# A change to a kernel

A Trainium2 kernel in Tile for eight cores. Each change is traced through the code before it is run; then its result is given, and at the end why.

## The inputs

From the reference program:

~~~python
kernel_name = 'mk_adj_preln_d4_adj_r2_e48ccd'
~~~

The reference program's inputs, by name, type and shape, before any split over the cores:

~~~text
x: bfloat16 [4096, 128]
adj: bfloat16 [4096, 4096]
L0_gnn_W_in: bfloat16 [128, 128]
L0_gnn_W_out: bfloat16 [128, 128]
L2_gnn_weight: bfloat16 [256, 128]
L3_gnn_W: bfloat16 [128, 128]
L3_gnn_b: bfloat16 [128]
~~~

## The kernel

This version passes the check below.

~~~python
from concourse import mybir
from concourse.masks import make_identity
BF = mybir.dt.bfloat16
F32 = mybir.dt.float32
ALU = mybir.AluOpType
ACT = mybir.ActivationFunctionType
CORES = ("core_a", "core_b", "hbm")
G = [list(range(8))]
EPS = 1e-5
def input_shard_spec():
    return {"x": (CORES, None), "adj": (CORES, None)}
def kernel(tc, ins, outs):
    nc = tc.nc
    x, adj, out = ins["x"], ins["adj"], outs[0]
    from contextlib import ExitStack
    with ExitStack() as ctx:
        sb = ctx.enter_context(tc.sbuf_pool(name="sb", bufs=1))
        wk = ctx.enter_context(tc.sbuf_pool(name="wk", bufs=3))
        ps = ctx.enter_context(tc.psum_pool(name="ps", bufs=1))
        A0 = [sb.tile([128, 512], BF, name=f"A0_{b}") for b in range(4)]
        A = [None] + [sb.tile([128, 4, 512], BF, name=f"A{s}") for s in range(1, 8)]
        AT = [sb.tile([128, 2, 512], BF, name=f"AT{j}") for j in range(16)]
        xs = sb.tile([128, 4, 128], BF, name="xs")
        wio = sb.tile([128, 256], BF, name="wio")
        wa = sb.tile([128, 128], BF, name="wa")
        wb = sb.tile([128, 128], BF, name="wb")
        w3 = sb.tile([128, 128], BF, name="w3")
        b3 = sb.tile([128, 128], BF, name="b3")
        ones = sb.tile([128, 128], BF, name="ones")
        ftp = [sb.tile([128, 2, 128], BF, name=f"ftp{h}") for h in range(2)]
        ident = sb.tile([128, 128], BF, name="ident")
        ctx.enter_context(tc.manual_schedule(engines={mybir.EngineType.PE, mybir.EngineType.DVE, mybir.EngineType.Activation, mybir.EngineType.SP, mybir.EngineType.Pool}))
        nc.scalar.preload_act_table(ACT.Sqrt)
        make_identity(nc, ident[:])
        nc.sync.dma_start(out=xs[:], in_=x.rearrange("(p b) f -> p b f", b=4))
        av = adj.rearrange("(p b) j -> p b j", b=4)
        for b in range(4):
            nc.sync.dma_start(out=A0[b][:], in_=av[:, b, 0:512])
            if b == 1:
                nc.sync.dma_start(out=wio[:, 0:128], in_=ins["L0_gnn_W_in"][:, :])
                nc.sync.dma_start(out=wio[:, 128:256], in_=ins["L0_gnn_W_out"][:, :])
        for s in range(1, 8):
            nc.sync.dma_start(out=A[s][:], in_=av[:, :, s * 512:(s + 1) * 512])
        nc.sync.dma_start(out=wa[:], in_=ins["L2_gnn_weight"][0:128, :])
        nc.sync.dma_start(out=wb[:], in_=ins["L2_gnn_weight"][128:256, :])
        nc.sync.dma_start(out=w3[:], in_=ins["L3_gnn_W"][:, :])
        nc.gpsimd.memset(b3[:], 0.0)
        nc.sync.dma_start(out=b3[0:1, :], in_=ins["L3_gnn_b"][None, :])
        nc.gpsimd.memset(ones[:], 1.0)
        for h in range(2):
            nc.gpsimd.memset(ftp[h][:], 0.0)
        warm = sb.tile([128, 512], BF, name="warm")
        nc.vector.memset(warm[:], 0.0)
        def bank(tag, bufs, shape=(128, 512), dt=F32):
            return ps.tile(list(shape), dt, name=tag, tag=tag, bufs=bufs)
        def keep_warm(n, cols=512):
            dump = bank("misc", 2)
            for _ in range(n):
                nc.tensor.matmul(dump[:, 0:cols], warm[:, 0:128], warm[:, 0:cols], start=True, stop=True)
        keep_warm(5)
        gall = sb.tile([128, 8, 516], BF, name="gall")
        rs0 = [sb.tile([128, 8, 258], BF, name=f"rs0_{h}") for h in range(2)]
        rs1 = [sb.tile([128, 8, 128], BF, name=f"rs1_{c}") for c in range(4)]
        h2a = [sb.tile([128, 8, 128], BF, name=f"h2a_{c}") for c in range(4)]
        h3a = [sb.tile([128, 8, 128], BF, name=f"h3a_{c}") for c in range(4)]
        x1a = [sb.tile([128, 8, 128], BF, name=f"x1a_{c}") for c in range(4)]
        fin = [sb.tile([128, 8, 256], BF, name=f"fin_{c}") for c in range(5)]
        bufs = [gall, *rs0, *rs1, *h2a, *h3a, *x1a, *fin]
        nsem = len(bufs)
        gi = sb.tile([128, 4, 129], BF, name="gi")
        go = sb.tile([128, 4, 129], BF, name="go")
        snd0 = [sb.tile([128, 8, 2, 129], BF, name=f"snd0_{h}") for h in range(2)]
        snd1 = [sb.tile([128, 8, 128], BF, name=f"snd1_{c}") for c in range(4)]
        h1 = [sb.tile([128, 128], BF, name=f"h1_{b}") for b in range(4)]
        h2 = [sb.tile([128, 128], BF, name=f"h2_{c}") for c in range(4)]
        h2T = [sb.tile([128, 128], BF, name=f"h2T_{c}") for c in range(4)]
        h3 = [sb.tile([128, 128], BF, name=f"h3_{c}") for c in range(4)]
        x1s = [sb.tile([128, 128], BF, name=f"x1s_{c}") for c in range(4)]
        xo = [sb.tile([128, 2, 128], BF, name=f"xo_{c}") for c in range(5)]
        xp = [sb.tile([128, 128], F32, name=f"xp_{b}") for b in range(4)]
        x1 = [sb.tile([128, 128], F32, name=f"x1_{b}") for b in range(4)]
        x2 = [sb.tile([128, 128], F32, name=f"x2_{b}") for b in range(4)]
        x3p = [sb.tile([128, 2, 128], F32, name=f"x3_{h}") for h in range(2)]
        x3 = [x3p[b // 2][:, b % 2, :] for b in range(4)]
        eps = sb.tile([128, 1], F32, name="eps")
        nc.vector.memset(eps[:], EPS)
        def layernorm_relu(dst, src):
            st = wk.tile([128, 6], F32, name="st", bufs=4)
            mv = wk.tile([128, 2], F32, name="mv", bufs=4)
            rstd = wk.tile([128, 1], F32, name="rstd", bufs=4)
            r = wk.tile([128, 128], F32, name="r", bufs=4)
            def variance():
                nc.vector.bn_aggr(mv[:], st[:])
                nc.scalar.activation(rstd[:], mv[:, 1:2], ACT.Sqrt, bias=eps[:])
            return [lambda: nc.vector.bn_stats(st[:], src),
                    variance,
                    lambda: nc.vector.tensor_scalar(r[:], src, mv[:, 0:1], 0.0, ALU.subtract, ALU.max),
                    lambda: nc.vector.reciprocal(rstd[:], rstd[:]),
                    lambda: nc.vector.tensor_scalar(dst, r[:], rstd[:], None, ALU.mult)]
        def weave(first, second=(), lag=0):
            first, second = list(first), list(second)
            for i in range(max(len(first), lag + len(second))):
                if i < len(first):
                    first[i]()
                if 0 <= i - lag < len(second):
                    second[i - lag]()
        h0 = sb.tile([128, 4, 128], BF, name="h0")
        h0T = sb.tile([128, 4, 128], BF, name="h0T")
        nc.vector.memset(gi[:, :, 128:129], 1.0)
        nc.vector.memset(go[:, :, 128:129], 1.0)
        st0 = wk.tile([128, 4, 6], F32, name="st0", bufs=1)
        mv0 = wk.tile([128, 4, 2], F32, name="mv0", bufs=1)
        rs = wk.tile([128, 4], F32, name="rs", bufs=1)
        nm = wk.tile([128, 2], F32, name="nm", bufs=1)
        r0 = wk.tile([128, 2, 128], F32, name="r0", bufs=1)
        for b in range(4):
            nc.vector.bn_stats(st0[:, b, :], xs[:, b, :])
        for b in range(4):
            nc.vector.bn_aggr(mv0[:, b, :], st0[:, b, :])
        nc.scalar.activation(rs[:], mv0[:, :, 1:2].rearrange("p b o -> p (b o)"), ACT.Sqrt, bias=eps[:])
        for b in range(2):
            nc.vector.tensor_scalar(r0[:, b, :], xs[:, b, :], mv0[:, b, 0:1], 0.0, ALU.subtract, ALU.max)
        nc.vector.reciprocal(rs[:], rs[:])
        nc.vector.scalar_tensor_tensor(nm[:], mv0[:, 2:4, 0:1].rearrange("p b o -> p (b o)"), -1.0, rs[:, 2:4], ALU.mult, ALU.mult)
        for b in range(2):
            nc.vector.tensor_scalar(h0[:, b, :], r0[:, b, :], rs[:, b:b + 1], None, ALU.mult)
        for b in range(2, 4):
            nc.scalar.activation(h0[:, b, :], xs[:, b, :], ACT.Relu, bias=nm[:, b - 2:b - 1], scale=rs[:, b:b + 1])
        def tile_of(s, bq, b):
            return A[s][:, b, bq:512:4] if s else A0[b][:, bq:512:4]
        def project(h):
            pt = bank("misc", 2, (128, 256), BF)
            for k in range(2):
                nc.tensor.transpose(pt[:, k * 128:(k + 1) * 128], h0[:, 2 * h + k, :], ident[:])
            nc.vector.tensor_copy(h0T[:, 2 * h:2 * h + 2, :], pt[:].rearrange("p (b f) -> p b f", b=2))
        def project2(h):
            pg = bank("med", 2)
            for k in range(2):
                nc.tensor.matmul(pg[:, k * 256:(k + 1) * 256], h0T[:, 2 * h + k, :], wio[:], start=True, stop=True)
            v = pg[:].rearrange("p (k w f) -> p k w f", k=2, w=2)
            nc.vector.tensor_copy(go[:, 2 * h:2 * h + 2, 0:128], v[:, :, 1, :])
            nc.scalar.copy(gi[:, 2 * h:2 * h + 2, 0:128], v[:, :, 0, :])
        with tc.collective(replica_groups=G, shared_outs=[t[:] for t in bufs], sems=nsem) as cc:
            sem = dict(zip([id(t) for t in bufs], cc.sems))
            def bcast(dst, src, part=slice(0, 128), **how):
                inc = cc.remote_dma_broadcast_einops(dst[part, :, :], src, remote_sem=sem[id(dst)], **how)
                cc.wait_inc(sem[id(dst)], inc, acquire=[dst[:]])
            AG = dict(repeat="R p f -> S p R f")
            A2A = dict(rearrange="R p S f -> S p R f")
            def partials(s, hb):
                pc = bank("med", 2, (128, 2, 129))
                for bb in range(2):
                    for b in range(4):
                        nc.tensor.matmul(pc[:, bb, :], tile_of(s, 2 * hb + bb, b), go[:, b, :], start=b == 0, stop=b == 3)
                if s == 7 and hb == 1:
                    nc.scalar.copy(snd0[hb][:, s, :, :], pc[:])
                else:
                    nc.vector.tensor_copy(snd0[hb][:, s, :, :], pc[:])
            def transposes(s, hb, eng):
                tp = bank("big", 4, (128, 2, 512), BF)
                for bb in range(2):
                    for b in range(4):
                        nc.tensor.transpose(tp[:, bb, b * 128:(b + 1) * 128], tile_of(s, 2 * hb + bb, b), ident[:])
                if eng == "v":
                    nc.vector.tensor_copy(AT[2 * s + hb][:], tp[:])
                else:
                    nc.scalar.copy(AT[2 * s + hb][:], tp[:])
            tp0 = [bank("big", 4, (128, 2, 512), BF) for _ in range(2)]
            for b in range(4):
                for bq in range(4):
                    nc.tensor.transpose(tp0[bq // 2][:, bq % 2, b * 128:(b + 1) * 128], tile_of(0, bq, b), ident[:])
            project(0)
            project(1)
            project2(0)
            project2(1)
            for hb in range(2):
                nc.scalar.copy(AT[hb][:], tp0[hb][:])
            transposes(1, 0, "s")
            transposes(1, 1, "s")
            bcast(gall, gi[:].rearrange("p b f -> p (b f)"), **AG)
            for s in range(8):
                if s > 5:
                    transposes(2, s - 6, "s")
                for hb in range(2):
                    partials(s, hb)
            for hb in range(2):
                bcast(rs0[hb], snd0[hb][:].rearrange("p s b f -> p s (b f)"), **A2A)
            def at(j, lo, hi):
                return AT[j // 2][:, j % 2, lo:hi]
            rsum = sb.tile([128, 4, 129], F32, name="rsum")
            d0 = sb.tile([128, 4], F32, name="d0")
            inv0 = sb.tile([128, 4], F32, name="inv0")
            inv1 = sb.tile([128, 4], F32, name="inv1")
            z = sb.tile([128, 4], F32, name="z")
            def l0_sum(h):
                t4 = wk.tile([128, 4, 258], BF, name="t4", bufs=2)
                t2 = wk.tile([128, 2, 258], BF, name="t2", bufs=2)
                nc.vector.tensor_add(t4[:], rs0[h][:, 0:4, :], rs0[h][:, 4:8, :])
                nc.vector.tensor_add(t2[:], t4[:, 0:2, :], t4[:, 2:4, :])
                nc.vector.tensor_add(rsum[:, 2 * h:2 * h + 2, :].rearrange("p b f -> p (b f)"), t2[:, 0, :], t2[:, 1, :])
            def l1_degrees():
                degc = rsum[:, :, 128:129].rearrange("p b o -> p (b o)")
                nc.gpsimd.tensor_scalar(z[:], degc, 0.0, None, ALU.is_equal)
                nc.gpsimd.tensor_add(inv1[:], degc, z[:])
                nc.vector.reciprocal(inv1[:], inv1[:])
                nc.gpsimd.tensor_scalar(z[:], z[:], -1.0, 1.0, ALU.mult, ALU.add)
                nc.gpsimd.tensor_mul(inv1[:], inv1[:], z[:])
            for i in range(10):
                transposes(3 + i // 2, i % 2, "s" if i % 2 else "v")
                if i == 6:
                    l0_sum(0)
            l0_sum(1)
            degc = rsum[:, :, 128:129].rearrange("p b o -> p (b o)")
            nc.vector.scalar_tensor_tensor(d0[:], degc, 0.0, degc, ALU.is_le, ALU.max)
            nc.vector.reciprocal(inv0[:], d0[:])
            nc.vector.scalar_tensor_tensor(xp[0][:], rsum[:, 0, 0:128], inv0[:, 0:1], xs[:, 0, :], ALU.mult, ALU.add)
            for b in range(1, 4):
                nc.gpsimd.tensor_scalar(xp[b][:], rsum[:, b, 0:128], inv0[:, b:b + 1], None, ALU.mult)
                nc.gpsimd.tensor_add(xp[b][:], xp[b][:], xs[:, b, :])
            acc = []
            rd = [wk.tile([128, 1], F32, name="rd", bufs=4) for _ in range(4)]
            rd1 = [wk.tile([128, 1], F32, name="rd1", bufs=4) for _ in range(4)]
            for b in range(4):
                acc.append(bank("big", 4, (128, 129)) if b < 2 else bank("med", 2, (128, 129)))
                for j in range(32):
                    nc.tensor.matmul(acc[b][:], at(j, b * 128, (b + 1) * 128), gall[:, j // 4, (j % 4) * 129:(j % 4 + 1) * 129],
                                     start=j == 0, stop=j == 31)
            def row_degree(b):
                deg = acc[b][:, 128:129]
                return [lambda: nc.vector.tensor_scalar(rd1[b][:], deg, 0.0, None, ALU.is_le),
                        lambda: nc.vector.scalar_tensor_tensor(rd[b][:], deg, 1.0, rd1[b][:], ALU.mult, ALU.max),
                        lambda: nc.vector.reciprocal(rd[b][:], rd[b][:])]
            for f in row_degree(0):
                f()
            for b in range(4):
                nc.vector.scalar_tensor_tensor(x1[b][:], acc[b][:, 0:128], rd[b][:], xp[b][:], ALU.mult, ALU.add)
                weave(layernorm_relu(h1[b][:], x1[b][:]), row_degree(b + 1) if b < 3 else (), 1)
            l1_degrees()
            def l1_mm(pbs, c, b):
                for s in range(8):
                    nc.tensor.matmul(pbs[s // 4][:, s % 4 * 128:(s % 4 + 1) * 128], tile_of(s, c, b), h1[b][:],
                                     start=b == 0 and s % 4 == 0, stop=b == 3, skip_group_check=True)
            def l1_send(pbs, c):
                for hs in range(2):
                    dst = snd1[c][:, hs * 4:hs * 4 + 4, :]
                    src = pbs[hs][:].rearrange("p (s f) -> p s f", s=4)
                    if hs == 0 and c != 2:
                        nc.vector.tensor_copy(dst, src)
                    else:
                        nc.scalar.copy(dst, src)
                bcast(rs1[c], snd1[c][:], **A2A)
            def l1_sum(c):
                sm = bank("misc", 2, (128, 128))
                for r in range(8):
                    nc.tensor.matmul(sm[:], ident[:], rs1[c][:, r, :], start=r == 0, stop=r == 7)
                return [lambda: nc.vector.scalar_tensor_tensor(x2[c][:], sm[:], inv1[:, c:c + 1], x1[c][:], ALU.mult, ALU.add),
                        *layernorm_relu(h2[c][:], x2[c][:]),
                        lambda: bcast(h2a[c], h2[c][:], **AG)]
            def l1_sum_vector(c):
                u4 = wk.tile([128, 4, 128], BF, name="u4", bufs=1)
                u2 = wk.tile([128, 2, 128], BF, name="u2", bufs=1)
                u1 = wk.tile([128, 128], F32, name="u1", bufs=1)
                return [lambda: nc.vector.tensor_add(u4[:], rs1[c][:, 0:4, :], rs1[c][:, 4:8, :]),
                        lambda: nc.vector.tensor_add(u2[:], u4[:, 0:2, :], u4[:, 2:4, :]),
                        lambda: nc.vector.tensor_add(u1[:], u2[:, 0, :], u2[:, 1, :]),
                        lambda: nc.vector.scalar_tensor_tensor(x2[c][:], u1[:], inv1[:, c:c + 1], x1[c][:], ALU.mult, ALU.add),
                        *layernorm_relu(h2[c][:], x2[c][:]),
                        lambda: bcast(h2a[c], h2[c][:], **AG)]
            def l2_own(c):
                tr = bank("med", 2, (128, 128), BF)
                nc.tensor.transpose(tr[:], h2[c][:], ident[:])
                nc.scalar.copy(h2T[c][:], tr[:])
            ROWS = [(128, slice(0, 128), slice(b, b + 1)) for b in range(4)]
            class Pass:
                def __init__(self, src, pieces, evac):
                    self.pieces = pieces
                    self.F = [bank("big", 4, (128, bs.stop - bs.start, w)) for w, _, bs in pieces]
                    self.done = [0] * len(pieces)
                    self.src = src
                    self.evac = evac
                    self.ft = [None] * len(pieces)
                def run(self, i, *cs):
                    w, rows, bs = self.pieces[i]
                    for c in cs:
                        for r in range(8):
                            j = 4 * r + c
                            rhs = AT[j // 2][:, j % 2, :].rearrange("q (b p) -> q b p", b=4)[:, bs, rows]
                            nc.tensor.matmul(self.F[i][:], self.src[c][:, r, :], rhs,
                                             start=self.done[i] == 0, stop=self.done[i] == 31)
                            self.done[i] += 1
                    if self.done[i] == 32 and w < 128:
                        self.ft[i] = ftp[bs.start // 2]
                        nc.vector.tensor_copy(self.ft[i][:, :, rows], self.F[i][:])
                    elif self.done[i] == 32:
                        self.ft[i] = wk.tile([128, bs.stop - bs.start, w], BF, name=f"ft{w}_{bs.stop - bs.start}", bufs=4)
                        if self.evac == "s":
                            nc.scalar.copy(self.ft[i][:], self.F[i][:])
                        elif self.evac == "g":
                            nc.gpsimd.tensor_copy(self.ft[i][:], self.F[i][:])
                        else:
                            nc.vector.tensor_copy(self.ft[i][:], self.F[i][:])
            pbs = {c: [bank("big", 4) for _ in range(2)] for c in range(2)}
            for b in range(3):
                for c in range(2):
                    l1_mm(pbs[c], c, b)
            for c in range(2):
                l1_mm(pbs[c], c, 3)
                l1_send(pbs[c], c)
            pb2 = [bank("big", 4) for _ in range(2)]
            for b in range(4):
                l1_mm(pb2, 2, b)
            l1_send(pb2, 2)
            weave(l1_sum_vector(0))
            pb3 = [bank("big", 4) for _ in range(2)]
            for b in range(2):
                l1_mm(pb3, 3, b)
            sum1 = l1_sum(1)
            for b in range(2, 4):
                l1_mm(pb3, 3, b)
            l1_send(pb3, 3)
            sum2 = l1_sum(2)
            weave(sum1, sum2, 3)
            l2 = Pass(h2a, ROWS, "s")
            l2_pn = {}
            def l2_mm(b):
                l2_pn[b] = bank("med", 2, (128, 128))
                nc.tensor.matmul(l2_pn[b][:], h2T[b][:], wa[:], start=True, stop=False)
                nc.tensor.matmul(l2_pn[b][:], l2.ft[b][:, 0, :], wb[:], start=False, stop=True)
            def l2_post(b):
                return [lambda: nc.vector.tensor_add(x3[b], l2_pn[b][:], x2[b][:]),
                        *layernorm_relu(h3[b][:], x3[b]),
                        lambda: bcast(h3a[b], h3[b][:], **AG)]
            l2.run(0, 0)
            l2.run(1, 0)
            weave(l1_sum(3))
            l2.run(2, 0)
            l2_own(0)
            l2.run(3, 0)
            l2.run(0, 1)
            l2_own(1)
            l2.run(1, 1)
            l2.run(2, 1)
            l2_own(2)
            l2.run(3, 1)
            l2.run(0, 2)
            l2_own(3)
            l2.run(0, 3)
            l2.run(1, 2)
            l2_mm(0)
            l2.run(1, 3)
            l2.run(2, 2)
            l2_mm(1)
            weave(l2_post(0), l2_post(1), 4)
            l2.run(2, 3)
            l2.run(3, 2)
            l2.run(3, 3)
            l2_mm(2)
            l3 = Pass(h3a, ROWS, "v")
            l3.run(0, 0)
            l2_mm(3)
            weave(l2_post(2), l2_post(3), 4)
            nc.scalar.preload_act_table(ACT.Silu)
            def l3_mm(pn, ft):
                nc.tensor.matmul(pn, ones[:], b3[:], start=True, stop=False)
                nc.tensor.matmul(pn, ft, w3[:], start=False, stop=True)
            def l3a_out(b):
                pn = bank("med", 2, (128, 128))
                l3_mm(pn[:], l3.ft[b][:, 0, :])
                nc.scalar.activation(x1s[b][:], pn[:], ACT.Silu)
                bcast(x1a[b], x1s[b][:], **AG)
            l3.run(1, 0)
            l3.run(0, 1)
            l3.run(1, 1)
            l3.run(2, 0, 1)
            l3.run(0, 2)
            l3.run(1, 2)
            l3.run(0, 3)
            l3.run(1, 3)
            l3a_out(0)
            l3.run(2, 2)
            l3a_out(1)
            l3.run(2, 3)
            l3.run(3, 0)
            l3a_out(2)
            l3.run(3, 1, 2, 3)
            cuts = [(0, 0, 64), (0, 64, 128), (2, 0, 64), (2, 64, 96), (2, 96, 128)]
            l4 = Pass(x1a, [(hi - lo, slice(lo, hi), slice(b, b + 2)) for b, lo, hi in cuts], "v")
            l4.run(0, 0)
            l3a_out(3)
            def l3b_out(i):
                w, rows, bs = l4.pieces[i]
                pn = bank("med", 2, (128, 2, 128))
                sl = wk.tile([128, 2, 128], F32, name="sl")
                for k in range(2):
                    l3_mm(pn[:, k, :], l4.ft[i][:, k, :])
                nc.scalar.activation(sl[rows, :, :], pn[rows, :, :], ACT.Silu)
                nc.vector.tensor_add(xo[i][rows, :, :], sl[rows, :, :], x3p[bs.start // 2][rows, :, :])
                bcast(fin[i], xo[i][rows, :, :].rearrange("p k f -> p (k f)"), part=rows, **AG)
            def store(i):
                w, rows, bs = l4.pieces[i]
                nc.sync.dma_start(out=out.rearrange("(r p b) f -> p r b f", r=8, b=4)[rows, :, bs, :],
                                  in_=fin[i][rows, :, :].rearrange("p r (b f) -> p r b f", b=2))
            l4.run(1, 0)
            for c in range(1, 3):
                for i in range(2):
                    l4.run(i, c)
            l4.run(0, 3)
            l4.run(1, 3)
            l4.run(2, 0)
            l3b_out(0)
            store(0)
            l4.run(2, 1)
            l3b_out(1)
            store(1)
            l4.run(2, 2, 3)
            l4.run(3, 0)
            l4.run(3, 1)
            l3b_out(2)
            l4.run(3, 2, 3)
            l4.run(4, 0)
            l4.run(4, 1)
            l3b_out(3)
            store(3)
            store(2)
            l4.run(4, 2, 3)
            l3b_out(4)
            store(4)
~~~

## The check

Each version is built for the chip and then run in the instruction-level simulator with its race detector on. The run must end, and the outputs must be finite and agree with the reference within bounds. A version can fail by a data race, a semaphore race, a deadlock, NaN or inf, wrong values, a read of memory that it has not written, or a refusal by the build. The simulator fills memory that was never written with NaN and refuses most reads of bytes that still belong to an earlier tile. Tile gives a tile its slot at its first write; tiles of one tag take their slots in the order in which the code first writes them, while other ready work may be reordered; a deadlock over slots is found when the kernel is built.

## Change 1, to the kernel above

~~~diff
--- before.py
+++ after.py
@@ -19,7 +19,9 @@
         ps = ctx.enter_context(tc.psum_pool(name="ps", bufs=1))
         A0 = [sb.tile([128, 512], BF, name=f"A0_{b}") for b in range(4)]
         A = [None] + [sb.tile([128, 4, 512], BF, name=f"A{s}") for s in range(1, 8)]
-        AT = [sb.tile([128, 2, 512], BF, name=f"AT{j}") for j in range(16)]
+        AT = [sb.tile([128, 2, 512], BF, name=f"AT{j}") for j in range(14)]
+        S7 = sb.tile([128, 16, 128], BF, name="S7")
+        AT7 = sb.tile([128, 2, 512, 2], BF, name="BT")
         xs = sb.tile([128, 4, 128], BF, name="xs")
         wio = sb.tile([128, 256], BF, name="wio")
         wa = sb.tile([128, 128], BF, name="wa")
@@ -41,6 +43,7 @@
                 nc.sync.dma_start(out=wio[:, 128:256], in_=ins["L0_gnn_W_out"][:, :])
         for s in range(1, 8):
             nc.sync.dma_start(out=A[s][:], in_=av[:, :, s * 512:(s + 1) * 512])
+        nc.sync.dma_start(out=S7[:], in_=adj.rearrange("(a g) (s k r) -> s k a g r", g=16, s=8, k=4)[7])
         nc.sync.dma_start(out=wa[:], in_=ins["L2_gnn_weight"][0:128, :])
         nc.sync.dma_start(out=wb[:], in_=ins["L2_gnn_weight"][128:256, :])
         nc.sync.dma_start(out=w3[:], in_=ins["L3_gnn_W"][:, :])
@@ -185,8 +188,12 @@
                     partials(s, hb)
             for hb in range(2):
                 bcast(rs0[hb], snd0[hb][:].rearrange("p s b f -> p s (b f)"), **A2A)
-            def at(j, lo, hi):
-                return AT[j // 2][:, j % 2, lo:hi]
+            def at(j):
+                return AT[j // 2][:, j % 2, :] if j < 28 else AT7[:, j // 2 - 14, :, j % 2]
+            def transposes7(h):
+                i = S7[:].rearrange("p g r -> p (g r)").bitcast(F32).rearrange("p (g c h) -> p h g c", g=16, h=2)[:, h]
+                o = AT7[:, h].rearrange("p n w -> p (n w)").bitcast(F32).rearrange("p (b a k) -> p k b a", b=4, k=4)
+                nc.vector.transpose(o, i)
             rsum = sb.tile([128, 4, 129], F32, name="rsum")
             d0 = sb.tile([128, 4], F32, name="d0")
             inv0 = sb.tile([128, 4], F32, name="inv0")
@@ -195,9 +202,9 @@
             def l0_sum(h):
                 t4 = wk.tile([128, 4, 258], BF, name="t4", bufs=2)
                 t2 = wk.tile([128, 2, 258], BF, name="t2", bufs=2)
-                nc.vector.tensor_add(t4[:], rs0[h][:, 0:4, :], rs0[h][:, 4:8, :])
-                nc.vector.tensor_add(t2[:], t4[:, 0:2, :], t4[:, 2:4, :])
-                nc.vector.tensor_add(rsum[:, 2 * h:2 * h + 2, :].rearrange("p b f -> p (b f)"), t2[:, 0, :], t2[:, 1, :])
+                return [lambda: nc.vector.tensor_add(t4[:], rs0[h][:, 0:4, :], rs0[h][:, 4:8, :]),
+                        lambda: nc.vector.tensor_add(t2[:], t4[:, 0:2, :], t4[:, 2:4, :]),
+                        lambda: nc.vector.tensor_add(rsum[:, 2 * h:2 * h + 2, :].rearrange("p b f -> p (b f)"), t2[:, 0, :], t2[:, 1, :])]
             def l1_degrees():
                 degc = rsum[:, :, 128:129].rearrange("p b o -> p (b o)")
                 nc.gpsimd.tensor_scalar(z[:], degc, 0.0, None, ALU.is_equal)
@@ -205,16 +212,15 @@
                 nc.vector.reciprocal(inv1[:], inv1[:])
                 nc.gpsimd.tensor_scalar(z[:], z[:], -1.0, 1.0, ALU.mult, ALU.add)
                 nc.gpsimd.tensor_mul(inv1[:], inv1[:], z[:])
-            for i in range(10):
+            for i in range(8):
                 transposes(3 + i // 2, i % 2, "s" if i % 2 else "v")
-                if i == 6:
-                    l0_sum(0)
-            l0_sum(1)
-            degc = rsum[:, :, 128:129].rearrange("p b o -> p (b o)")
-            nc.vector.scalar_tensor_tensor(d0[:], degc, 0.0, degc, ALU.is_le, ALU.max)
-            nc.vector.reciprocal(inv0[:], d0[:])
-            nc.vector.scalar_tensor_tensor(xp[0][:], rsum[:, 0, 0:128], inv0[:, 0:1], xs[:, 0, :], ALU.mult, ALU.add)
-            for b in range(1, 4):
+                if i in (2, 4):
+                    transposes7(i // 2 - 1)
+            def l0_degrees(h):
+                degc = rsum[:, 2 * h:2 * h + 2, 128:129].rearrange("p b o -> p (b o)")
+                return [lambda: nc.vector.scalar_tensor_tensor(d0[:, 2 * h:2 * h + 2], degc, 0.0, degc, ALU.is_le, ALU.max),
+                        lambda: nc.vector.reciprocal(inv0[:, 2 * h:2 * h + 2], d0[:, 2 * h:2 * h + 2])]
+            def l0_x(b):
                 nc.gpsimd.tensor_scalar(xp[b][:], rsum[:, b, 0:128], inv0[:, b:b + 1], None, ALU.mult)
                 nc.gpsimd.tensor_add(xp[b][:], xp[b][:], xs[:, b, :])
             acc = []
@@ -223,18 +229,23 @@
             for b in range(4):
                 acc.append(bank("big", 4, (128, 129)) if b < 2 else bank("med", 2, (128, 129)))
                 for j in range(32):
-                    nc.tensor.matmul(acc[b][:], at(j, b * 128, (b + 1) * 128), gall[:, j // 4, (j % 4) * 129:(j % 4 + 1) * 129],
+                    nc.tensor.matmul(acc[b][:], at(j)[:, b * 128:(b + 1) * 128], gall[:, j // 4, (j % 4) * 129:(j % 4 + 1) * 129],
                                      start=j == 0, stop=j == 31)
             def row_degree(b):
                 deg = acc[b][:, 128:129]
                 return [lambda: nc.vector.tensor_scalar(rd1[b][:], deg, 0.0, None, ALU.is_le),
                         lambda: nc.vector.scalar_tensor_tensor(rd[b][:], deg, 1.0, rd1[b][:], ALU.mult, ALU.max),
                         lambda: nc.vector.reciprocal(rd[b][:], rd[b][:])]
-            for f in row_degree(0):
-                f()
+            weave(row_degree(0))
+            weave(l0_sum(0) + l0_degrees(0))
+            nc.vector.scalar_tensor_tensor(xp[0][:], rsum[:, 0, 0:128], inv0[:, 0:1], xs[:, 0, :], ALU.mult, ALU.add)
+            l0_x(1)
             for b in range(4):
                 nc.vector.scalar_tensor_tensor(x1[b][:], acc[b][:, 0:128], rd[b][:], xp[b][:], ALU.mult, ALU.add)
-                weave(layernorm_relu(h1[b][:], x1[b][:]), row_degree(b + 1) if b < 3 else (), 1)
+                second = row_degree(b + 1) if b < 3 else []
+                if b == 0:
+                    second = l0_sum(1) + l0_degrees(1) + [lambda: l0_x(2), lambda: l0_x(3)] + second
+                weave(layernorm_relu(h1[b][:], x1[b][:]), second, 1)
             l1_degrees()
             def l1_mm(pbs, c, b):
                 for s in range(8):
@@ -284,7 +295,7 @@
                     for c in cs:
                         for r in range(8):
                             j = 4 * r + c
-                            rhs = AT[j // 2][:, j % 2, :].rearrange("q (b p) -> q b p", b=4)[:, bs, rows]
+                            rhs = at(j).rearrange("q (b p) -> q b p", b=4)[:, bs, rows]
                             nc.tensor.matmul(self.F[i][:], self.src[c][:, r, :], rhs,
                                              start=self.done[i] == 0, stop=self.done[i] == 31)
                             self.done[i] += 1
@@ -420,8 +431,8 @@
             l4.run(4, 0)
             l4.run(4, 1)
             l3b_out(3)
+            store(2)
             store(3)
-            store(2)
             l4.run(4, 2, 3)
             l3b_out(4)
             store(4)
~~~

### Trace

1. Hunks in order.
 - `AT` drops from 16 tiles to 14; new `S7` [128,16,128] and `AT7` [128,2,512,2], both BF.
 - One new SP load fills `S7` from `adj`, queued between `A[7]` and `wa`.
 - `at(j)` returns all 512 columns, from `AT7` for j ≥ 28. `transposes7(h)` is a new DVE transpose through F32 views.
 - `l0_sum` returns a list. The transpose loop runs 8 trips, with `transposes7` at i = 2 and 4.
 - `l0_degrees(h)` and `l0_x(b)` replace the whole-width degree code, and the sums move after the `acc` matmuls.
 - `Pass.run` uses `at(j)`. `store(2)` and `store(3)` swap.

2. Space, bytes per partition. The change removes 2×2048 and adds 16·128·2 = 4096 plus 2·512·2·2 = 4096, so it grows by 4096. The large parts: A0 and A 32768, AT 28672, S7 and AT7 8192, inputs, weights and warm 5120, gall and rs0 16512, rs1/h2a/h3a/x1a 32768, fin 20480, gi/go 2064, snd0 and snd1 16448, the h1..x1s group 5120, xo 2560, xp/x1/x2/x3p 8192, h0/h0T 2048, rsum and small ones about 2150. That is about 183100. Pool `wk` adds about 16300 (t4 4128, t2 2064, sl 3072, r 2048, the rest small). Total about 199400. The Trainium skill's SBUF page gives about 208 KiB usable, 212992 bytes, so roughly 13 KB remain.

3. What must `at(28..31)` hold? From `tile_of(s, bq, b)` = `A[s][:, b, bq:512:4]`, the old AT put on partition m, column b·128+p, the value adj[4p+b, 512s+4m+bq]. For s = 7, j = 28+bq. `AT7[:, j // 2 - 14, :, j % 2]` gives h = 0,0,1,1 and w = 0,1,0,1, so bq = 2h+w. Needed: AT7[m, h, 128b+p, w] = adj[4p+b, 3584+4m+2h+w].

4. What does the load put in `S7`? `"(a g) (s k r) -> s k a g r"` with g=16, s=8, k=4 gives a=32, r=128. Index 7 leaves [4,32,16,128]. Partition 32k+a, free (g,r), holds adj[16a+g, 3584+128k+r]. Sizes: 4·32 = 128 partitions, 16·128 elements.

5. The source has four dims and `S7[:]` three. Is that a mis-address? The destination as written keeps its 128 partitions in dim 0, so it does not itself step partitions in a later dim, which is the case the skill's DMA page warns of. That page also reports DMAs whose two sides had their dims split differently, for DRAM to DRAM. How the builder matches the shapes is not printed; element order and count agree. Each run is 256 bytes and 2048 runs are far below 65,535 per engine, even with k = 4. No cast: the other `adj` loads go to BF tiles on the same queue.

6. Input of the transpose. 2048 BF elements become 1024 words; `(g c h)` with g=16, h=2 gives c=32. Word 64g+2c+h covers r = 4c+2h+w. So `i` is [128,16,32], 16 blocks of 32 words in each 32-partition quadrant. The skill's VectorE page says the DVE transposes 32×32 blocks independently. Block g in quadrant k, element (a,c), goes to partition 32k+c, position a of output block g.

7. Output. `AT7[:, h]` is 1024 BF, 512 words; `(b a k)` with b=4, k=4 gives a=32, word n = 128b+4a+k'. Iterated as k', b, a, block g = 4k'+b. The value's row is 16a+4k'+b = 4(4a+k')+b, so p = 4a+k' and n = 128b+p. The column is 3584+128k+4c+2h+w with m = 32k+c, giving 3584+4m+2h+w. First block g=0: k'=0, b=0. Middle g=6: k'=1, b=2. Last g=15: k'=3, b=3, a=31 gives n = 384+124+3 = 511. All match step 3, and every word of both halves is written exactly once.

8. Legality of `nc.vector.transpose(o, i)`: SBUF to SBUF, 4-byte views with aligned starts, at most three free dims. `o` is [128,4,4,32] against [128,16,32]; free counts are both 512 and the innermost run is 32 on both sides. Whether the builder compares shapes literally is not printed. Could a pair with a zero upper BF become a subnormal and be lost? A transpose has no arithmetic, but the skill does not say whether this instruction keeps subnormals; it does report fp32 subnormals passing through the DVE adder on bit patterns.

9. Readers of `AT7`. The `acc` stationary slice `at(j)[:, b * 128:(b + 1) * 128]` steps 2 elements; `partials` already feeds step-4 stationary slices. `Pass.run` rearranges 512 columns into 4×128 with step 2. Both are in program order after i=2 and i=4 wrote h=0 and h=1, and the overlap of the same tile gives the edge. Remaining `AT` indexes: loop i=0..7 writes AT[6]..AT[13] (s = 3..6); AT[0..5] come from `tp0`, s=1 and s=2. j=27 reads AT[13]. Nothing reads AT[14].

10. PSUM tag `big`: two fewer tiles, each still evacuated by DVE or ACT, then `acc[0]`, `acc[1]`, then four `pbs`. Could `pbs` wait for ever? They need slots from the last `tp` tiles and from `acc[0]`, `acc[1]`, freed by `x1[0]`, `x1[1]` on DVE. Those need `xp[0]`, `xp[1]`, `rd`, `rs0`, and no later PE work. `rs0` is sent before the loop on every core. No cycle.

11. Moved sums. `weave(row_degree(0))`, then `l0_sum(0) + l0_degrees(0)` writes rsum[:,0:2] and inv0[:,0:2]; `xp[0]` reads column 0 and `l0_x(1)` column 1. At b=0 the weave's second list has 3+2+2+3 = 10 entries with lag 1, so 11 trips: `l0_sum(1)` on trips 1..3, degrees on 4..5, `l0_x(2)`, `l0_x(3)` on 6..7, `row_degree(1)` on 8..10. x1[1] follows with rd[1] ready; x1[2], x1[3] read xp[2], xp[3] across Pool to DVE, tracked dependencies. `l1_degrees` reads all four degree columns after both halves. Closures bind h and b as parameters or literals. t4 and t2 have two slots for two calls.

12. `store(2)` now precedes `store(3)` on SP. `fin[2]` was broadcast before `fin[3]`, each with its own semaphore, and both target distinct row ranges. No increment changed.

13. Weighing: indices, slots, order and space all close. The riskiest new access is the F32-view transpose into `AT7`; `"p (b a k) -> p k b a"` closes it, since it restores n = 128b+p. What remains is a possible refusal over unequal dims in the `S7` load or the transpose, which no printed line establishes. The forecast is a pass.

Verdict before the run: it passes the check (chance of passing: 82 in 100).

### Result

The version passed the check.

## Why change 1 passed

A near version deadlocked:

~~~text
concourse.bass_interp.DeadlockException: Deadlock detected!
Tile AT7_129 (needed by I-559, InstStreamTranspose from kernel.py::196) is waiting for a slot of tag 'AT7' (without tag= or offset=, a tile's tag is its name) of pool 'sb' (bufs=1); all of that tag's slots are held by AT7_121.
If the tiles on a line above must be live at the same time, raise bufs= for their tag or give some of them another tag.
Core 0, ins I-579, InstTensorCopy from kernel.py::168 deadlocked waiting for instruction I-559, InstStreamTranspose from kernel.py::196 to start in instruction I-579
[cut]
~~~

From that version to this one:

~~~diff
--- before.py
+++ after.py
@@ -22,5 +22,5 @@
         AT = [sb.tile([128, 2, 512], BF, name=f"AT{j}") for j in range(14)]
         S7 = sb.tile([128, 16, 128], BF, name="S7")
-        AT7 = sb.tile([128, 2, 512, 2], BF, name="AT7")
+        AT7 = sb.tile([128, 2, 512, 2], BF, name="BT")
         xs = sb.tile([128, 4, 128], BF, name="xs")
         wio = sb.tile([128, 256], BF, name="wio")
~~~

It holds because the new tile has a tag of its own. In pool `sb` a tile's tag is its name, with `bufs=1`. `AT = [... name=f"AT{j}") for j in range(14)]` already makes a tile named AT7. The new tile is a Python variable `AT7`, but it is named otherwise: `AT7 = sb.tile([128, 2, 512, 2], BF, name="BT")`.

The near version differs only in `name="AT7"`. There the list's tile `AT[7]` is first written by `transposes(3, 1, "s")` at i = 1 and takes the single slot (`AT7_121` in the message). At i = 2 `transposes7(0)`, I-559, InstStreamTranspose, needs the slot for `AT7_129`. The holder is still needed: `at(14)` and `at(15)` read `AT[7]` in the `acc` matmuls and in every `Pass`. Those readers come later, and each `acc` chain reaches `at(28)`, which reads the tile that cannot start. I-579, an InstTensorCopy, waits for I-559 to start, likely as a later vector copy in the fixed order. The rule, one slot per name in this pool, is stated by the message; the code supplies the clash.

With "BT" both tiles live at once, and the transpose's index map then gives `at(28..31)` the right columns.

The trace in hindsight. Steps 3, 4, 6 and 7 decided the values: the element map recounts correctly, ending at n = 384+124+3 = 511. No number is false on recount: the space total, the 11 weave trips and the loop's AT[6]..AT[13] hold. Step 13 claims too much: "indices, slots, order and space all close". Step 10 checked only the PSUM tag `big`; no step compared the name "BT" with the names AT0 to AT13, which is where the near version deadlocked. Steps 5 and 8 left the builder's shape matching open; the pass shows this load and this transpose are accepted and give values within bounds in the simulator. Whether the chip's transpose keeps every subnormal pattern is not run.

To carry over. When a change adds a tile to a one-slot pool whose tags default to names, compare the new `name=` string, not the Python variable, with every name that an f-string loop generates there. A clash between two tiles that must live together deadlocks the build.
